# Residual block: group norm, two quantised 3x3 convolutions, batch norms, skip

A Trainium2 kernel in raw Bass, and a series of changes to it. Each change is traced through the code, then its result is given.

The kernel group-normalises 16 image pairs, runs a 3x3 convolution, batch norm with ReLU, a second 3x3 convolution and batch norm, then adds the skip terms and stores. Each activation is split into a high and a low FP16 part in `split`, made by the scalar and vector engines. TensorE accumulates both parts per round into PSUM banks chosen by `bank_of`, four rounds per pair and phase. The scalar engine evacuates the rounds into `slots`, overwriting the pair's input there, while the vector engine builds the batch statistics and later the outputs. The engines are ordered by hand with semaphores such as `hi_ready`, `lo_ready`, `round_done`, `evacuated`, `first_affine_ready` and `stored`.

## The inputs

The reference program's inputs, by name, type and shape:

~~~text
x: float32 [32, 64, 56, 56]
L0_conv_w1: float32 [64, 64, 3, 3]
L0_conv_b1: float32 [64]
L0_conv_gamma1: float32 [64]
L0_conv_beta1: float32 [64]
L0_conv_w2: float32 [64, 64, 3, 3]
L0_conv_b2: float32 [64]
L0_conv_gamma2: float32 [64]
L0_conv_beta2: float32 [64]
~~~

## The kernel

This version passes the check below. Parts that the changes do not touch are left out, as marked.

~~~python
from contextlib import ExitStack
import concourse.bass as bass
from concourse import mybir
F32 = mybir.dt.float32
F16 = mybir.dt.float16
BF16 = mybir.dt.bfloat16
U32 = mybir.dt.uint32
ALU = mybir.AluOpType
ACT = mybir.ActivationFunctionType
AX = mybir.AxisListType
P = 128
GN_EPS = 1e-5
BN_EPS = 1e-5
QMAX = 127.0
ROUND = 12582912.0
GN_SCALE = 512.0
GN_GAIN = GN_SCALE * 2.0 ** 0.5
BN_SCALE = 64.0
def conv_block_kernel(nc, x, w1, b1, g1, be1, w2, b2, g2, be2, out):
    NIMG, C, H, W = x.shape
    assert C == 64 and H == 56 and W == 56 and NIMG == 32
    NP = NIMG // 2
    PIX = H * W
    J = H // 2
    KB = J + 1
    AREA = 2 * KB * W
    RB = 7
    CH = RB * W
    NQ = J // RB
    NT = C * 9
    RES = 13
    SPILL = NP - RES
    LEAD = 2
    NJ = 2
    NPC = 5
    BUF = (0, 1, 2, 1)
    GN_CHUNK = 8 * W
    NGN = PIX // GN_CHUNK
    PAIR2 = [*range(SPILL, NP), *range(SPILL)]
    SLOT2 = [t + SPILL if t < RES - SPILL else t - (RES - SPILL) for t in range(NP)]
    IN_PSUM = 1
    AGAIN = (7,)
    RELOADED = {NP - 2: 4, NP - 1: 5}
# ... lines 44 to 46 left out
    SLOT3 = [None if u == IN_PSUM or u in AGAIN else SLOT2[ORDER3[RELOADED.get(u, u)]] for u in range(NP)]
    FREE = SLOT2[NP - 1]
    TWO_PASS = (0, 4, 5, 6)
    RING = [u for u in range(NP) if u not in TWO_PASS]
    CUTS0 = [0, CH, 2 * CH, 4 * CH, 6 * CH, PIX]
    PARTS0 = len(CUTS0) - 1
    STORES = [PARTS0, 2, 2, 2, 2, 2, 2, 2, 1, 1, 1, 1, 1, 1, 2, 4]
    STRIP = AREA - PIX
    EARLY = RES * STRIP
    IN_STRIPS = 4
    CUTS2 = {u: (0, EARLY if u == IN_STRIPS else PIX // 2, PIX) for u in TWO_PASS}
    ACT_MADE = [*((t, j) for t in range(3) for j in range(1, 4)), (4, None)]
    SUMMED = [(4, 0), (4, 2), (4, 3)] + [(t, q) for t in range(5, 13) for q in (1, 0, 2, 3)] + [(13, 0), (13, 2), (14, 0), (14, 2), (15, 0)]
    BN_PLAN = {4: [(0, 0)], 5: [(0, 1), (0, 2)], 6: [(0, 3), (1, 0)], 7: [(1, 1), (1, 2)], 8: [(1, 3), (2, 0)],
               9: [(2, 1), (2, 2)], 10: [(2, 3), (3, 0)], 11: [(3, 1), (3, 2)], 12: [(3, 3)],
               14: [(4, 1), (13, 1), (13, 3), (14, 1)], 15: [(14, 3), (15, 1), (15, 2), (15, 3)]}
    BN_ORDER = [[r for t in sorted(BN_PLAN) for r in BN_PLAN[t]], [(t, q) for t in range(NP) for q in range(NQ)]]
    BN_GROUPS = ((16, 23, 24), (16, 32, 48, 60, 63, 64))
    assert sorted([*SUMMED, *BN_ORDER[0]]) == BN_ORDER[1]
    SPILL_AT = (6, 8, 10)
    LOAD_BEHIND = {0: (5,), 1: (6,), 2: (7, 8), 3: (9, 10), 4: (11,), 5: (12,)}
    with ExitStack() as ctx:
        def sb(name, shape, dt):
            return ctx.enter_context(nc.sbuf_tensor(name, shape, dt))
        def psum(name, shape, dt):
            return ctx.enter_context(nc.psum_tensor(name, shape, dt))
        def sem(name):
            return ctx.enter_context(nc.semaphore(name))
        y1_spill = nc.dram_tensor("y1_spill", [SPILL, P, AREA], F32, kind="Internal").ap()
        y2_spill = nc.dram_tensor("y2_spill", [SPILL - 1, P, PIX], F32, kind="Internal").ap()
# ... lines 77 to 128 left out
        bn_tup = sb("bn_tup", [P, 4 * 2 * NQ, 6], F32)
        bn_mv = sb("bn_mv", [P, 2], F32)
        bn_acc = [sb(f"bn_acc{n}", [P, 2], F32) for n in (1, 2)]
        bn_w = sb("bn_w", [P, 2, 12], F32)
        bn_affine = sb("bn_affine", [P, 2, 2], F32)
        bn_sd = sb("bn_sd", [P, 2], F32)
        again_w = sb("again_w", [P, 3 + len(AGAIN)], F32)
        conv_ps = psum("conv_ps", [P, NQ, 2, 512], F32)
        stat_ps = conv_ps[:, NQ - 1, 0]
        wt_ps = conv_ps[:, NQ - 1, 1].bitcast(BF16)
        weights_loaded = [sem(f"weights_loaded{n}") for n in (1, 2)]
        params_loaded = sem("params_loaded")
        consts_set = sem("consts_set")
# ... lines 142 to 164 left out
        gn_pool = sem("gn_pool")
        gn_scale_ready = sem("gn_scale_ready")
        gn_coef_ready = sem("gn_coef_ready")
        act_ready = sem("act_ready")
        direct_act = [sem(f"direct_act{n}") for n in (1, 2)]
        hi_ready = [sem(f"hi_ready{n}") for n in (1, 2)]
        lo_ready = [sem(f"lo_ready{n}") for n in (1, 2)]
        round_done = [sem(f"round_done{n}") for n in (1, 2)]
        evacuated = [sem(f"evacuated{n}") for n in (1, 2)]
        bn_seen = [sem(f"bn_seen{n}") for n in (1, 2)]
        squared = sem("squared")
        half_taken = sem("half_taken")
        half_seen = sem("half_seen")
# ... lines 178 to 186 left out
        y1_loaded = [sem(f"y1_loaded{n}") for n in range(SPILL)]
        y2_spilled = [sem(f"y2_spilled{n}") for n in range(SPILL - 1)]
        strips_loaded = sem("strips_loaded")
        y2_loaded = [sem(f"y2_loaded{n}") for n in range(SPILL - 1)]
        skip_coef = sem("skip_coef")
        again_coef = sem("again_coef")
        x3_loaded = [sem(f"x3_loaded{u}") for u in range(NP)]
        first_affine_ready = sem("first_affine_ready")
        two_affine_ready = sem("two_affine_ready")
        diag_clear = sem("diag_clear")
        skip_diag_ready = sem("skip_diag_ready")
        scale_diag_ready = sem("scale_diag_ready")
        part_diag_ready = sem("part_diag_ready")
# ... lines 200 to 215 left out
        A1, B1, A2, B2 = bn_w[:, 0, 8:9], bn_w[:, 0, 9:10], bn_w[:, 1, 8:9], bn_w[:, 1, 9:10]
        def pair_view(t, i):
            return t[2 * i:2 * i + 2].rearrange("n c h w -> (n c) (h w)")
        def piece(ap, ph, j):
            flat = lambda a: a.rearrange("p s r w -> p s (r w)")
            if ph == 0:
                v = ap[:, 0:2 * (J - 1) * W].rearrange("p (s r w) -> p s r w", s=2, w=W)
                first, stop = ((0, 10), (10, 17), (17, 24), (24, J - 1))[j]
                return [flat(v[:, :, first:stop])] + ([ap[:, 2 * (J - 1) * W:PIX]] if j == 3 else [])
            v = ap.rearrange("p (s r w) -> p s r w", s=2, w=W)
            first, stop = ((0, 9), (9, 16), (16, 23), (23, KB))[j]
            return [flat(v[:, :, first:stop])]
        def whole(ap, ph):
            return ap[:, 0:PIX] if ph == 0 else ap
        def slot_of(ph, t):
            return slots[:, (t % RES) if ph == 0 else SLOT2[t]]
        def hi_of(t):
            return split[:, t % 2, 0]
        def lo_of(t):
            return split[:, t % 2, 1]
        def round_rows(slot, ph, q):
            if ph == 0:
                v = slot.rearrange("p (s m) -> p s m", s=2)[:, :, W:]
            else:
                v = slot[:, 0:PIX].rearrange("p (s m) -> p s m", s=2)
            return v[:, :, q * CH:(q + 1) * CH]
        def slot3(u):
            return slots[:, SLOT3[u]]
# ... lines 244 to 253 left out
        def bank_of(ph, t, q, a):
            if (ph, t, q) == (1, NP - 1, NQ - 1):
                return conv_ps[:, NQ - 1, a]
            return conv_ps[:, BUF[q], a]
        def rounds_of(ap, first, stop):
            return ap.rearrange("p (s m) -> p s m", s=2)[:, :, first * CH:stop * CH]
        def banked(ap, u, k):
            if u == IN_PSUM or u in AGAIN:
                return rounds_of(ap, k, k + 1)
            return ap[:, 2 * k * CH:2 * (k + 1) * CH].rearrange("p (s m) -> p s m", s=2)
        def sums_in(k):
            return conv_ps[:, k, :, 0:CH]
        def out_of(u):
            return x3[u] if u == IN_PSUM or u in AGAIN else slot3(u)[:, 0:PIX]
        def again_sums1(q):
            return conv_ps[:, 0, :, 0:CH + W] if q == 0 else sums_in(q)
        def again_rows2(ap, q):
            v = ap.rearrange("p (s r m) -> p s r m", s=2, m=W)
            first = 0 if q == 0 else RB * q + 1
            return v[:, :, first:RB * q + RB + 1].rearrange("p s r m -> p s (r m)")
        def half_of(u, k):
            return slice(CUTS2[u][k], CUTS2[u][k + 1])
        def strips(ap):
            return ap.rearrange("p (s m) -> p s m", s=RES)
        def nth(u, k):
            return NQ * RING.index(u) + k + 1
        def first_two(u):
            return PARTS0 + 2 * (TWO_PASS.index(u) - 1)
# ... lines 282 to 286 left out
        def _(sp):
# ... lines 288 to 290 left out
            def load_in_quarters(t):
                n = PIX // 4
                for k in range(4):
                    sp.dma_start(slots[:, t, k * n:(k + 1) * n], pair_view(x, t)[:, k * n:(k + 1) * n]).then_inc(x_loaded[t], 16)
# ... lines 295 to 327 left out
            def load(u):
                first = EARLY if u == IN_STRIPS else 0
                sp.dma_start(x3[u][:, first:], pair_view(x, PAIR3[u])[:, first:]).then_inc(x3_loaded[u], 16)
            def wait_stored(u):
                sp.wait_ge(stored[u], 16 * STORES[u])
            def wait_out(u):
                if u in TWO_PASS:
                    sp.wait_ge(two_out, first_two(u) + 2)
                else:
                    sp.wait_ge(ring_out, nth(u, NQ - 1))
            sp.wait_ge(evacuated[1], NQ * (2 * SPILL + 1))
            sp.wait_ge(lo_ready[1], NQ)
            load(7)
            sp.wait_ge(lo_ready[1], NQ * NP)
            load(0)
            sp.dma_start(slots[:, :, PIX:AREA], strips(pair_view(x, PAIR3[IN_STRIPS])[:, 0:EARLY])).then_inc(strips_loaded, 16)
            sp.wait_ge(round_done[1], NQ * (NP - 1))
            load(1)
            sp.wait_ge(round_done[1], NQ * NP)
            load(2)
            def store_first():
                for k in range(PARTS0):
                    cols = slice(CUTS0[k], CUTS0[k + 1])
                    sp.wait_ge(two_out, k + 1)
                    sp.dma_start(pair_view(out, PAIR3[0])[:, cols], out_of(0)[:, cols]).then_inc(stored[0], 16)
                    sp.dma_start(x3[3][:, cols], pair_view(x, PAIR3[3])[:, cols]).then_inc(x3_loaded[3], 16)
            def store_half(u, k):
                cols = half_of(u, k)
                sp.wait_ge(two_out, first_two(u) + k + 1)
                sp.dma_start(pair_view(out, PAIR3[u])[:, cols], out_of(u)[:, cols]).then_inc(stored[u], 16)
            def reload_sums(n):
                u = NP - 2 + n
                wait_stored(RELOADED[u])
                sp.wait_ge(y2_spilled[n], 16)
                sp.dma_start(slot3(u)[:, 0:PIX], y2_spill[n]).then_inc(y2_loaded[n], 16)
            def store_ring(u):
                n = NQ // STORES[u]
                for first in range(0, NQ, n):
                    sp.wait_ge(ring_out, nth(u, first + n - 1))
                    if u == IN_PSUM or u in AGAIN:
                        view = lambda ap: rounds_of(ap, first, first + n)
                    else:
                        view = lambda ap: ap[:, 2 * first * CH:2 * (first + n) * CH]
                    sp.dma_start(view(pair_view(out, PAIR3[u])), view(out_of(u))).then_inc(stored[u], 16)
            store_first()
            store_ring(1)
# ... lines 374 to 386 left out
            load(9)
            store_half(5, 0)
            store_half(5, 1)
            wait_out(5)
            load(10)
            reload_sums(0)
            store_half(6, 0)
            store_half(6, 1)
            wait_out(6)
            load(11)
            reload_sums(1)
            store_ring(7)
            wait_out(7)
            load(12)
            load(13)
            store_ring(8)
            wait_out(8)
            load(15)
            wait_stored(7)
# ... lines 406 to 411 left out
        def _(pool):
# ... lines 413 to 435 left out
            STEPS = 7
# ... lines 437 to 483 left out
        def _(sc):
# ... lines 485 to 489 left out
            def affine(ph, t):
                if ph == 0:
                    return ACT.Identity, gn_b_all[:, t:t + 1], gn_s_all[:, t:t + 1]
                return ACT.Relu, B1, A1
            def wait_source(ph, t):
                if ph == 0:
                    sc.wait_ge(gn_coef_ready, t + 1)
                elif t >= NP - SPILL:
                    sc.wait_ge(y1_loaded[t - (NP - SPILL)], 16)
                else:
                    sc.wait_ge(halo_done, 32 * (PAIR2[t] + 1))
            def hi_whole(ph, t):
                func, bias, scale = affine(ph, t)
                wait_source(ph, t)
                nc.scalar.activation(whole(hi_of(t), ph), whole(slot_of(ph, t), ph), func, bias=bias,
                                     scale=scale).then_inc(hi_ready[ph], NQ)
            def hi_piece(ph, t, j):
                func, bias, scale = affine(ph, t)
                if j == 0:
                    wait_source(ph, t)
                for h, a in zip(piece(hi_of(t), ph, j), piece(slot_of(ph, t), ph, j)):
                    ins = nc.scalar.activation(h, a, func, bias=bias, scale=scale)
                ins.then_inc(hi_ready[ph], 1)
            def hi_and_act(t, j):
                hi_piece(0, t, j)
                func, bias, scale = affine(0, t)
                for a in piece(slot_of(0, t), 0, j):
                    ins = nc.scalar.activation(a, a, func, bias=bias, scale=scale)
                ins.then_inc(act_ready, 1)
            def act_whole(t):
                func, bias, scale = affine(0, t)
                a = whole(slot_of(0, t), 0)
                nc.scalar.activation(a, a, func, bias=bias, scale=scale).then_inc(act_ready, 1)
            def evacuate(ph, t, q):
                sc.wait_ge(round_done[ph], NQ * t + q + 1)
                if ph == 1 and q == 0 and t < 2:
                    if t == 0:
                        sc.wait_ge(hi_ready[1], NQ)
                        sc.wait_ge(direct_act[1], NQ)
                    else:
                        sc.wait_ge(lo_ready[1], 2 * NQ)
                dst = round_rows(slot_of(ph, t), ph, q)
                src, bias, scale = conv_ps[:, BUF[q], :, 0:CH], par[:, 3 * ph:3 * ph + 1], evac_scale[:, ph:ph + 1]
                total = None
                if ph == 0 and (t, q) in SUMMED:
                    n = SUMMED.index((t, q))
                    total = ysums[:, 0, n:n + 1]
                if (ph, t, q) == (0, NP - 1, NQ - 1):
                    nc.scalar.activation(dst[:, 1], src[:, 1], ACT.Identity, bias=bias, scale=scale).then_inc(half_taken, 1)
                    sc.wait_ge(half_seen, 1)
                    dst, src = dst[:, 0], src[:, 0]
                nc.scalar.activation(dst, src, ACT.Identity, bias=bias, scale=scale, accum_out=total).then_inc(evacuated[ph], 1)
            def sum_squares(t, q):
                if (t, q) in SUMMED:
# ... lines 544 to 546 left out
                    nc.scalar.activation(squares[n % 2], conv_ps[:, BUF[q], :, 0:CH], ACT.Square, bias=par[:, 0:1],
                                         scale=evac_scale[:, 0:1], accum_out=ysums[:, 1, n:n + 1]).then_inc(squared, 1)
            def weight_round(n):
                sc.wait_ge(inverse_ready, n + 1)
                nc.scalar.activation(wraw[n], wraw[n], ACT.Identity, bias=pos_round,
                                     scale=wstat[0:C, n + 2:n + 3]).then_inc(rounded, 1)
# ... lines 553 to 557 left out
            def gn_sqrt(t):
                sc.wait_ge(gn_var_ready, t + 1)
                nc.scalar.activation(gn_sd[:, :], gn_tmp[:, t % 2, 2:3], ACT.Sqrt).then_inc(gn_sd_ready, 1)
# ... lines 561 to 623 left out
            def bn_sqrt(ph):
                sc.wait_ge(bn_var_ready[ph], 1)
                nc.scalar.activation(bn_sd[:, ph:ph + 1], bn_w[:, ph, 3:4], ACT.Sqrt, scale=-1.0).then_inc(bn_sd_ready[ph], 1)
            bn_sqrt(0)
            sc.wait_ge(bn_coef_ready[0], 1)
# ... lines 629 to 641 left out
                    hi_whole(1, t + 1)
                    for q in range(3):
                        evacuate(1, t, q)
            bn_sqrt(1)
            def first_affine(k):
                y = out_of(0)[:, CUTS0[k]:CUTS0[k + 1]]
                nc.scalar.activation(y, y, ACT.Identity, bias=skip_b[:, PAIR3[0]:PAIR3[0] + 1],
                                     scale=A2).then_inc(first_affine_ready, 1)
            def two_affine(u, k):
                y = out_of(u)[:, half_of(u, k)]
                nc.scalar.activation(y, y, ACT.Identity, bias=skip_b[:, PAIR3[u]:PAIR3[u] + 1],
                                     scale=A2).then_inc(two_affine_ready, 1)
            def seed_last(k):
                nc.scalar.activation(sums_in(k), sums_in(k), ACT.Identity, bias=bn_w[:, 1, 11:12],
                                     scale=bn_w[:, 1, 10:11]).then_inc(seeded, 1)
            def seed(u, k):
                if k == 0:
                    sc.wait_ge(x3_loaded[u], 16 * (PARTS0 if u == 3 else 1))
                sc.wait_ge(ring_out, nth(u, k) - NQ)
                i = PAIR3[u]
                nc.scalar.activation(sums_in(k), banked(x3[u], u, k), ACT.Identity, bias=skip_b[:, i:i + 1],
                                     scale=skip_s[:, i:i + 1]).then_inc(seeded, 1)
            def again_affine(r):
                i = PAIR3[AGAIN[r]]
                return again_w[:, 3 + r:4 + r], gn_s_all[:, i:i + 1]
            def make_act1(r):
                bias, scale = again_affine(r)
                sc.wait_ge(again_coef, len(AGAIN))
                sc.wait_ge(x3_loaded[AGAIN[r]], 16)
                sc.wait_ge(ring_out, nth(2, NQ - 1))
                nc.scalar.activation(again_fp32[r], x3[AGAIN[r]], ACT.Identity, bias=bias, scale=scale).then_inc(again_act1, 1)
            def make_hi1(r):
                bias, scale = again_affine(r)
                sc.wait_ge(stored[IN_PSUM], 16 * STORES[IN_PSUM])
                nc.scalar.activation(again1[r][:, 0], x3[AGAIN[r]], ACT.Identity, bias=bias, scale=scale).then_inc(again_hi1, 1)
            def make_act2(r, q):
                sc.wait_ge(again_coef, len(AGAIN) + 2)
                if q == 0:
                    sc.wait_ge(again_lo1, r + 1)
                sc.wait_ge(again_conv1, NQ * r + q + 1)
                src = again_sums1(q)
                nc.scalar.activation(again_rows2(again2[r][:, 0], q), src, ACT.Relu, bias=again_w[:, 1:2],
                                     scale=again_w[:, 0:1]).then_inc(again_hi2, 1)
                nc.scalar.activation(src, src, ACT.Identity, bias=again_w[:, 1:2], scale=again_w[:, 0:1]).then_inc(again_act2, 1)
            def seed_again(r, q):
                sc.wait_ge(again_coef, len(AGAIN) + 3)
                sc.wait_ge(again_conv2, NQ * r + q + 1)
                nc.scalar.activation(sums_in(q), sums_in(q), ACT.Identity, bias=again_w[:, 2:3],
                                     scale=bn_w[:, 1, 10:11]).then_inc(seeded, 1)
            sc.wait_ge(skip_coef, 3)
            first_affine(0)
            first_affine(1)
            sc.wait_ge(last_affine, 1)
            for k in range(3):
                seed_last(k)
                first_affine(k + 2)
            sc.wait_ge(kept_warm, 1)
            seed_last(3)
# ... lines 700 to 720 left out
        def _(dve):
            def chain(semaphore):
                n = 0
                def step(ins):
                    nonlocal n
                    n += 1
                    ins.then_inc(semaphore, 1)
                    dve.wait_ge(semaphore, n)
# ... lines 729 to 731 left out
            def make_identities():
                setup_step(nc.vector.memset(idx[:, 0:1], 0.0))
                for n in (1, 2, 4, 8, 16):
                    setup_step(nc.vector.tensor_scalar(idx[:, n:2 * n], idx[:, 0:n], float(n), None, ALU.add))
                setup_step(nc.vector.transpose(idxt, idx))
                nc.vector.tensor_tensor(eye, idxt, idx, ALU.is_equal).then_inc(eye_made, 1)
                dve.wait_ge(eye_made, 1)
                dve.wait_ge(consts_set, 1)
                nc.vector.tensor_copy(identf[0:32, 0:32], eye[0:32])
                setup_step(nc.vector.tensor_copy(identf[32:C, 32:C], eye[32:C]))
                nc.vector.tensor_copy(identb, identf).then_inc(ident_made, 1)
# ... lines 743 to 765 left out
            def conv1_matrix():
                dve.wait_ge(transposed, 1)
                nc.vector.tensor_copy(wmat[0][:, :, :].rearrange("p t o -> p (t o)"), wt_ps[:, 0:NT]).then_inc(wmat_ready, 1)
            def conv2_matrix():
                dve.wait_ge(transposed, 2)
                nc.vector.tensor_scalar(wmat[1][:, :, :].rearrange("p t o -> p (t o)"), wt_ps[:, 0:NT], pow2[:, 0:1], None,
                                        ALU.mult).then_inc(wmat_ready, 1)
# ... lines 773 to 785 left out
            def gn_aggregate(t):
                m = t % 2
                dve.wait_ge(gn_tuples, t + 1)
                if t >= 2:
                    dve.wait_ge(gn_coef_ready, t - 1)
                nc.vector.bn_aggr(gn_mv[:, m, :], gn_tup[:, m].rearrange("p a b -> p (a b)")).then_inc(gn_aggregated, 1)
                dve.wait_ge(gn_aggregated, t + 1)
                nc.vector.stream_shuffle(gn_swap[:, m, :], gn_mv[:, m, :], [n ^ 1 for n in range(32)]).then_inc(gn_swapped, 1)
            def gn_variance(t):
                m = t % 2
                tmp = lambda c: gn_tmp[:, m, c:c + 1]
                dve.wait_ge(gn_swapped, t + 1)
                nc.vector.tensor_tensor(gn_sum[:, m, :], gn_mv[:, m, :], gn_swap[:, m, :], ALU.add)
                gn_step(nc.vector.tensor_tensor(tmp(0), gn_mv[:, m, 0:1], gn_swap[:, m, 0:1], ALU.subtract))
                gn_step(nc.vector.tensor_scalar(tmp(1), tmp(0), tmp(0), 0.5, ALU.mult, ALU.mult))
                nc.vector.tensor_scalar(tmp(2), gn_sum[:, m, 1:2], tmp(1), 2 * GN_EPS, ALU.add, ALU.add).then_inc(gn_var_ready, 1)
            def gn_coefficients(t):
                m = t % 2
                tmp = lambda c: gn_tmp[:, m, c:c + 1]
                dve.wait_ge(gn_sd_ready, t + 1)
                gn_step(nc.vector.reciprocal(tmp(3), gn_sd[:, :]))
                gn_step(nc.vector.tensor_scalar(tmp(4), tmp(3), tmp(3), tmp(2), ALU.mult, ALU.mult))
                gn_step(nc.vector.tensor_scalar(tmp(5), tmp(4), -0.5 * GN_GAIN, 1.5 * GN_GAIN, ALU.mult, ALU.add))
                gn_step(nc.vector.tensor_tensor(gn_s_all[:, t:t + 1], tmp(5), tmp(3), ALU.mult))
                nc.vector.tensor_scalar(gn_b_all[:, t:t + 1], gn_s_all[:, t:t + 1], gn_sum[:, m, 0:1], -0.5, ALU.mult,
                                        ALU.mult).then_inc(gn_coef_ready, 1)
            acted = [0, 0]
            def apart(ph, t, j):
                return (t < 2 and j == 0) if ph == 0 else t == 0
            def area_of(ph, t, j):
                if apart(ph, t, j):
                    return slots[:, RES - 1] if ph == 0 else xa
                return slot_of(ph, t)
            def act(ph, t, j=None):
                scale, bias = (gn_s_all[:, t:t + 1], gn_b_all[:, t:t + 1]) if ph == 0 else (A1, B1)
                views = lambda ap: [whole(ap, ph)] if j is None else piece(ap, ph, j)
                if not apart(ph, t, j):
                    dve.wait_ge(hi_ready[ph], NQ * t + (NQ if j is None else j + 1))
                elif ph == 0:
                    dve.wait_ge(gn_coef_ready, t + 1)
                for a, s in zip(views(area_of(ph, t, j)), views(slot_of(ph, t))):
                    ins = nc.vector.tensor_scalar(a, s, scale, bias, ALU.mult, ALU.add)
                ins.then_inc(direct_act[ph], 1)
                acted[ph] += 1
            def lo(ph, t, j=None):
                views = lambda ap: [whole(ap, ph)] if j is None else piece(ap, ph, j)
                dve.wait_ge(hi_ready[ph], NQ * t + (NQ if j is None else j + 1))
                made = (t, j) if (t, j) in ACT_MADE else (t, None)
                if ph == 0 and made in ACT_MADE:
                    dve.wait_ge(act_ready, ACT_MADE.index(made) + 1)
                else:
                    dve.wait_ge(direct_act[ph], acted[ph])
                for a, h, l in zip(views(area_of(ph, t, j)), views(hi_of(t)), views(lo_of(t))):
                    if ph == 0:
                        ins = nc.vector.tensor_tensor(l, a, h, ALU.subtract)
                    else:
                        ins = nc.vector.scalar_tensor_tensor(out=l, in0=a, scalar=0.0, in1=h, op0=ALU.max, op1=ALU.subtract)
                ins.then_inc(lo_ready[ph], NQ if j is None else 1)
            def act_and_lo(ph, t, j=None):
                act(ph, t, j)
                lo(ph, t, j)
# ... lines 847 to 874 left out
            def bn_accumulate(ph, first, stop, raw):
# ... lines 876 to 888 left out
                nc.vector.scalar_tensor_tensor(out=bn_acc[ph][:, :], in0=bn_mv[:, :], scalar=float(stop - first),
                                               in1=bn_acc[ph][:, :], op0=ALU.mult, op1=ALU.add).then_inc(bn_sums[ph], 1)
                dve.wait_ge(bn_sums[ph], BN_GROUPS[ph].index(stop) + 1)
            def bn_add_summed():
                step = bn_steps[0]
                dve.wait_ge(evacuated[0], NQ * (NP - 1) + 1)
                dve.wait_ge(squared, len(SUMMED))
                step(nc.vector.tensor_reduce(ytotal, ysums, AX.X, ALU.add))
                step(nc.vector.scalar_tensor_tensor(out=bn_acc[0][:, :], in0=ytotal, scalar=0.5 / CH, in1=bn_acc[0][:, :],
                                                    op0=ALU.mult, op1=ALU.add))
            def bn_coefficients(ph):
                step = chain(bn_chain[ph])
                v = lambda c: bn_w[:, ph, c:c + 1]
                mean, neg_mean, neg_var, root = v(0), v(4), v(3), v(5)
                half_gamma, beta = bn_affine[:, ph, 0:1], bn_affine[:, ph, 1:2]
                dve.wait_ge(bn_combined[ph], 1)
                step(nc.vector.tensor_copy(bn_w[:, ph, 0:2], combined_ps))
                step(nc.vector.scalar_tensor_tensor(out=v(2), in0=mean, scalar=mean, in1=v(1), op0=ALU.mult, op1=ALU.subtract))
                nc.vector.tensor_scalar(neg_var, v(2), 0.0, BN_EPS, ALU.min, ALU.subtract).then_inc(bn_var_ready[ph], 1)
                step(nc.vector.tensor_scalar(neg_mean, mean, -1.0, None, ALU.mult))
                dve.wait_ge(bn_sd_ready[ph], 1)
                step(nc.vector.reciprocal(root, bn_sd[:, ph:ph + 1]))
                nc.vector.tensor_tensor(v(7), root, half_gamma, ALU.mult)
                step(nc.vector.scalar_tensor_tensor(out=v(6), in0=root, scalar=root, in1=neg_var, op0=ALU.mult, op1=ALU.mult))
                step(nc.vector.scalar_tensor_tensor(out=v(8), in0=v(6), scalar=3.0, in1=v(7), op0=ALU.add, op1=ALU.mult))
                shift = nc.vector.scalar_tensor_tensor(out=v(9), in0=v(8), scalar=neg_mean, in1=beta, op0=ALU.mult, op1=ALU.add)
                if ph == 0:
                    shift.then_inc(bn_coef_ready[0], 1)
                else:
                    nc.vector.tensor_scalar(v(10), v(8), evac_scale[:, 1:2], None, ALU.mult)
                    step(shift)
                    nc.vector.tensor_scalar(skip_b[:, :], gn_b_all[:, :], v(9), None, ALU.add).then_inc(skip_coef, 1)
                    dve.wait_ge(skip_coef, 3)
                    nc.vector.tensor_scalar(again_w[:, 2:3], v(8), par[:, 3:4], v(9), ALU.mult, ALU.add).then_inc(again_coef, 1)
                    i = PAIR3[IN_PSUM]
                    nc.vector.tensor_scalar(v(11), v(8), par[:, 3:4], skip_b[:, i:i + 1], ALU.mult, ALU.add).then_inc(last_affine, 1)
            def skip_coefficients():
                for r, u in enumerate(AGAIN):
                    i = PAIR3[u]
                    nc.vector.tensor_copy(again_w[:, 3 + r:4 + r], gn_b_all[:, i:i + 1]).then_inc(again_coef, 1)
                nc.vector.tensor_scalar(again_w[:, 0:1], A1, evac_scale[:, 0:1], None, ALU.mult).then_inc(again_coef, 1)
                nc.vector.tensor_scalar(again_w[:, 1:2], A1, par[:, 0:1], B1, ALU.mult, ALU.add).then_inc(again_coef, 1)
                dve.wait_ge(again_coef, len(AGAIN))
                nc.vector.tensor_scalar(skip_s[:, :], gn_s_all[:, :], 1.0 / GN_SCALE, None, ALU.mult).then_inc(skip_coef, 1)
                nc.vector.tensor_scalar(gn_b_all[:, :], gn_b_all[:, :], 1.0 / GN_SCALE, None, ALU.mult).then_inc(skip_coef, 1)
                dve.wait_ge(skip_coef, 2)
            make_identities()
            for n in range(2):
                setup_step(nc.vector.memset(bn_acc[n][:, :], 0.0))
            gn_stats(0, 0, 4)
            weight_absmax(0)
            gn_stats(0, 4, 6)
            weight_scale(0)
            gn_stats(0, 6, NGN)
            gn_aggregate(0)
            gn_variance(0)
            gn_coefficients(0)
            conv1_matrix()
            act(0, 0, 0)
            lo(0, 0, 0)
            gn_stats(1, 0, 3)
            lo(0, 0, 1)
            gn_stats(1, 3, 5)
            lo(0, 0, 2)
# ... lines 953 to 1004 left out
                else:
                    bn_stats(0, *BN_PLAN.get(t, ()))
                if t + 1 < NP:
                    act_and_lo(0, t + 1)
            bn_coefficients(0)
            dve.wait_ge(bn_coef_ready[0], 1)
            act(1, 0, 0)
            act(1, 0, 1)
            lo(1, 0, 0)
            act(1, 0, 2)
            lo(1, 0, 1)
            act(1, 0, 3)
            lo(1, 0, 2)
# ... lines 1018 to 1034 left out
            def in_two(u, cols):
                xs, y = x3[u][:, cols], out_of(u)[:, cols]
                return (slots[:, :, PIX:AREA], strips(y)) if u == IN_STRIPS and cols.start == 0 else (xs, y)
            def sum_and_add(u, cols, affine_ready, n):
                xs, y = in_two(u, cols)
                dve.wait_ge(affine_ready, n)
                nc.vector.scalar_tensor_tensor(out=y, in0=xs, scalar=skip_s[:, PAIR3[u]:PAIR3[u] + 1], in1=y, op0=ALU.mult,
                                               op1=ALU.add).then_inc(two_summed, 1)
            def relu_and_add(u, cols, n):
                xs, y = in_two(u, cols)
                dve.wait_ge(two_summed, n)
                nc.vector.scalar_tensor_tensor(out=y, in0=y, scalar=0.0, in1=xs, op0=ALU.max, op1=ALU.add).then_inc(two_out, 1)
# ... lines 1047 to 1057 left out
            def finish(u, k):
                dve.wait_ge(skip_added, nth(u, k))
                nc.vector.scalar_tensor_tensor(out=banked(out_of(u), u, k), in0=sums_in(k), scalar=0.0, in1=banked(x3[u], u, k),
                                               op0=ALU.max, op1=ALU.add).then_inc(ring_out, 1)
            def again_low1(r):
                dve.wait_ge(again_act1, r + 1)
                dve.wait_ge(again_hi1, r + 1)
                nc.vector.tensor_tensor(again1[r][:, 1], again_fp32[r], again1[r][:, 0], ALU.subtract).then_inc(again_lo1, 1)
# ... lines 1066 to 1068 left out
                nc.vector.scalar_tensor_tensor(out=again_rows2(again2[r][:, 1], q), in0=again_sums1(q), scalar=0.0,
                                               in1=again_rows2(again2[r][:, 0], q), op0=ALU.max,
                                               op1=ALU.subtract).then_inc(again_lo2, 1)
            dve.wait_ge(x3_loaded[0], 16)
            for k in range(PARTS0):
                cols = slice(CUTS0[k], CUTS0[k + 1])
                sum_and_add(0, cols, first_affine_ready, k + 1)
                relu_and_add(0, cols, k + 1)
            for u in (1, 2, 3):
                dve.wait_ge(x3_loaded[u], 16 * (PARTS0 if u == 3 else 1))
                for k in range(NQ):
                    finish(u, k)
            again_low1(0)
# ... lines 1082 to 1106 left out
        def _(pe):
            def keep_warm(n, count):
                for _ in range(count):
                    nc.tensor.matmul(conv_ps[:, 0, 0, 0:CH], wmat[n][:, 0:2, :].rearrange("p t o -> p (t o)"),
                                     wmat[n][:, :, :].rearrange("p t o -> p (t o)")[:, 0:CH], start=True, stop=True)
            def spread_absmax(n):
                pe.wait_ge(absmax_ready, n + 1)
                nc.tensor.transpose(spread_ps, wabsb, identf).then_inc(absmax_spread, 1)
            def weight_transposes(n):
                for tap in range(9):
                    if tap in (0, 5):
                        pe.wait_ge(quantised, 2 * n + (1 if tap == 0 else 2))
                    for h in range(2):
                        mm = nc.tensor.transpose(wt_ps[C * h:C * h + C, tap * C:tap * C + C], wq[n][:, tap, :], identb)
                mm.then_inc(transposed, 1)
            TAPS = ((1, 1), (1, 0), (1, 2), (0, 1), (0, 0), (0, 2), (2, 1), (2, 0), (2, 2))
            def one_tile(ph, t, n, part, q, a, b, last):
                ky, kx = TAPS[n]
                src = part[C * a:C * a + C, t % 2]
                bank = bank_of(ph, t, q, a)[C * b:C * b + C, 0:CH].rearrange("p (r w) -> p r w", w=W)
                w0, w1 = max(0, 1 - kx), min(W, W + 1 - kx)
                lhs = wmat[ph][C * a:C * a + C, ky * 3 + kx, :]
                half = b if ph == 0 else a
                r0 = 1 if half == 0 and q == 0 and ky == 0 else 0
                r1 = RB - 1 if half == 1 and q == NQ - 1 and ky == 2 else RB
                if ph == 0:
                    rows = src[:, 0:PIX].rearrange("p (r w) -> p r w", w=W)
                    top = J * b + RB * q + ky - 1
                else:
                    rows = src.rearrange("p (s r w) -> p s r w", s=2, w=W)[:, b]
                    top = RB * q + ky
                    if half == 0 and q == NQ - 1 and ky == 2:
                        nc.tensor.matmul(bank[:, RB - 1, w0:w1], lhs, rows[:, 0, w0 + kx - 1:w1 + kx - 1], start=False, stop=False)
                        r1 = RB - 1
                return nc.tensor.matmul(bank[:, r0:r1, w0:w1], lhs, rows[:, top + r0:top + r1, w0 + kx - 1:w1 + kx - 1],
                                        start=n == 0 and part is hi_all, stop=last)
            hi_all, lo_all = split[:, :, 0], split[:, :, 1]
            def conv(ph, t, pieced=False, after=None):
                for q in range(NQ):
                    if q == 3 and (ph, t) == (1, NP - 1):
                        pe.wait_ge(bn_combined[0], 1)
                    elif q == 3:
                        pe.wait_ge(evacuated[ph], t * NQ + 2)
                    elif t >= 1:
                        pe.wait_ge(evacuated[ph], t * NQ + (-3, 0, -1)[q])
                    earlier = (t, 1) if q == 3 else (t - 1, (0, 3, 2)[q])
                    if ph == 0 and earlier in SUMMED:
                        pe.wait_ge(squared, SUMMED.index(earlier) + 1)
                    for part, ready in ((hi_all, hi_ready), (lo_all, lo_ready)):
                        if pieced:
                            pe.wait_ge(ready[ph], NQ * t + q + 1)
                        elif q == 0:
                            pe.wait_ge(ready[ph], t * NQ + NQ)
                        for n in range(9):
                            for a in range(2):
                                for b in range(2):
                                    mm = one_tile(ph, t, n, part, q, a, b, n == 8 and part is lo_all)
                    mm.then_inc(round_done[ph], 1)
                    if after and q in after:
                        after[q]()
            pe.wait_ge(ident_made, 1)
            pe.wait_ge(consts_set, 7)
            spread_absmax(0)
            keep_warm(1, 10)
            pe.wait_ge(qscale_ready, 1)
            pe.wait_ge(params_loaded, 6 * 16)
            nc.tensor.transpose(params_ps, par_rows[0:6], identf[0:6, 0:6]).then_inc(params_spread, 1)
            weight_transposes(0)
            keep_warm(1, 2)
            pe.wait_ge(wmat_ready, 1)
            for t in range(NPC):
                conv(0, t, True)
            for t in range(NPC, NP - 4):
                conv(0, t)
            conv(0, NP - 4, False, {2: lambda: spread_absmax(1)})
            conv(0, NP - 3)
            conv(0, NP - 2, False, {2: lambda: weight_transposes(1)})
            conv(0, NP - 1)
            def bn_combine(ph):
                pe.wait_ge(averages_made, 8)
                pe.wait_ge(bn_sums[ph], len(BN_GROUPS[ph]) - 1)
                if ph == 1:
                    pe.wait_ge(bn_seen[1], NQ * NP)
                nc.tensor.matmul(combined_ps, bn_avg[:, :], bn_acc[ph][:, :], start=ph == 0, stop=False, skip_group_check=ph == 1)
                pe.wait_ge(bn_sums[ph], len(BN_GROUPS[ph]))
                nc.tensor.matmul(combined_ps, bn_avg[:, :], bn_mv[:, :], start=False, stop=True,
                                 skip_group_check=ph == 1).then_inc(bn_combined[ph], 1)
            pe.wait_ge(evacuated[0], NQ * NP - 3)
            pe.wait_ge(squared, len(SUMMED))
            pe.wait_ge(wmat_ready, 2)
            keep_warm(1, 16)
            bn_combine(0)
            keep_warm(1, 18)
            pe.wait_ge(evacuated[0], NQ * NP)
            conv(1, 0, True)
            conv(1, 1, True)
            for t in range(2, NP):
                conv(1, t)
            bn_combine(1)
            pe.wait_ge(bn_sums[1], len(BN_GROUPS[1]))
            for _ in range(40):
                mm = nc.tensor.matmul(conv_ps[:, NQ - 1, 1, CH + 8:512], wmat[1][:, 0:2, :].rearrange("p t o -> p (t o)"),
                                      wmat[1][:, :, :].rearrange("p t o -> p (t o)")[:, 0:512 - CH - 8], start=False, stop=True,
                                      skip_group_check=True)
            mm.then_inc(kept_warm, 1)
            def add_skip(u):
                pe.wait_ge(skip_diag_ready, 2)
                pe.wait_ge(x3_loaded[u], 16)
                for k in range(NQ):
                    pe.wait_ge(seeded, nth(u, k))
                    xs = banked(x3[u], u, k)
                    for h in range(2):
                        mm = nc.tensor.matmul(sums_in(k)[:, h], skip_diag, xs[:, h], start=False, stop=True, skip_group_check=True)
                    mm.then_inc(skip_added, 1)
            def add_sums(u):
                pe.wait_ge(scale_diag_ready, 2)
# ... lines 1223 to 1303 left out
_INS = ['x', 'L0_conv_w1', 'L0_conv_b1', 'L0_conv_gamma1', 'L0_conv_beta1',
        'L0_conv_w2', 'L0_conv_b2', 'L0_conv_gamma2', 'L0_conv_beta2']
def kernel(**inputs):
# ... lines 1307 to 1312 left out
    for name in _INS:
        a = _np.ascontiguousarray(inputs[name])
        arrays[f"in_{name}_dram"] = a
        args.append(nc.dram_tensor(f"in_{name}_dram", a.shape, _mybir.dt.from_np(a.dtype), kind="ExternalInput").ap())
    shape = inputs["x"].shape
    args.append(nc.dram_tensor("out_0_dram", shape, _mybir.dt.float32, kind="ExternalOutput").ap())
# ... lines 1319 to 1322 left out
~~~

## The check

Each version is built for the chip and then run in the instruction-level simulator with its race detector on. The run must end, and the outputs must be finite and agree with the reference within bounds. A version can fail by a data race (a PSUM bank conflict among them), a semaphore race, a deadlock, NaN or inf, wrong values, a read of memory that it has not written, or a refusal by the build. The simulator fills memory that was never written with NaN and refuses most reads of bytes that still belong to an earlier tile.

## Change 1, to the kernel above

This one passes the check and is taken as given; a later change starts from it.

~~~diff
--- before.py
+++ after.py
@@ -50,7 +50,7 @@
     RING = [u for u in range(NP) if u not in TWO_PASS]
     CUTS0 = [0, CH, 2 * CH, 4 * CH, 6 * CH, PIX]
     PARTS0 = len(CUTS0) - 1
-    STORES = [PARTS0, 2, 2, 2, 2, 2, 2, 2, 1, 1, 1, 1, 1, 1, 2, 4]
+    STORES = [PARTS0, 2, 2, 2, 2, 2, 1, 1, 1, 1, 1, 1, 1, 1, 1, 1]
     STRIP = AREA - PIX
     EARLY = RES * STRIP
     IN_STRIPS = 4
@@ -132,7 +132,7 @@
         bn_w = sb("bn_w", [P, 2, 12], F32)
         bn_affine = sb("bn_affine", [P, 2, 2], F32)
         bn_sd = sb("bn_sd", [P, 2], F32)
-        again_w = sb("again_w", [P, 3 + len(AGAIN)], F32)
+        again_w = sb("again_w", [P, 3 + len(AGAIN) + 2], F32)
         conv_ps = psum("conv_ps", [P, NQ, 2, 512], F32)
         stat_ps = conv_ps[:, NQ - 1, 0]
         wt_ps = conv_ps[:, NQ - 1, 1].bitcast(BF16)
@@ -190,6 +190,8 @@
         y2_loaded = [sem(f"y2_loaded{n}") for n in range(SPILL - 1)]
         skip_coef = sem("skip_coef")
         again_coef = sem("again_coef")
+        first_shift = sem("first_shift")
+        first_moved = sem("first_moved")
         x3_loaded = [sem(f"x3_loaded{u}") for u in range(NP)]
         first_affine_ready = sem("first_affine_ready")
         two_affine_ready = sem("two_affine_ready")
@@ -229,6 +231,7 @@
             return ap[:, 0:PIX] if ph == 0 else ap
         def slot_of(ph, t):
             return slots[:, (t % RES) if ph == 0 else SLOT2[t]]
+        first_beta, first_b = (again_w[:, 3 + len(AGAIN) + n:4 + len(AGAIN) + n] for n in range(2))
         def hi_of(t):
             return split[:, t % 2, 0]
         def lo_of(t):
@@ -355,6 +358,9 @@
                 cols = half_of(u, k)
                 sp.wait_ge(two_out, first_two(u) + k + 1)
                 sp.dma_start(pair_view(out, PAIR3[u])[:, cols], out_of(u)[:, cols]).then_inc(stored[u], 16)
+            def store_whole(u):
+                wait_out(u)
+                sp.dma_start(pair_view(out, PAIR3[u]), out_of(u)).then_inc(stored[u], 16)
             def reload_sums(n):
                 u = NP - 2 + n
                 wait_stored(RELOADED[u])
@@ -390,13 +396,10 @@
             wait_out(5)
             load(10)
             reload_sums(0)
-            store_half(6, 0)
-            store_half(6, 1)
-            wait_out(6)
+            store_whole(6)
             load(11)
             reload_sums(1)
-            store_ring(7)
-            wait_out(7)
+            store_whole(7)
             load(12)
             load(13)
             store_ring(8)
@@ -645,8 +648,7 @@
             bn_sqrt(1)
             def first_affine(k):
                 y = out_of(0)[:, CUTS0[k]:CUTS0[k + 1]]
-                nc.scalar.activation(y, y, ACT.Identity, bias=skip_b[:, PAIR3[0]:PAIR3[0] + 1],
-                                     scale=A2).then_inc(first_affine_ready, 1)
+                nc.scalar.activation(y, y, ACT.Identity, bias=first_b, scale=A2).then_inc(first_affine_ready, 1)
             def two_affine(u, k):
                 y = out_of(u)[:, half_of(u, k)]
                 nc.scalar.activation(y, y, ACT.Identity, bias=skip_b[:, PAIR3[u]:PAIR3[u] + 1],
@@ -688,9 +690,9 @@
                 sc.wait_ge(again_conv2, NQ * r + q + 1)
                 nc.scalar.activation(sums_in(q), sums_in(q), ACT.Identity, bias=again_w[:, 2:3],
                                      scale=bn_w[:, 1, 10:11]).then_inc(seeded, 1)
+            sc.wait_ge(first_shift, 2)
+            first_affine(1)
             sc.wait_ge(skip_coef, 3)
-            first_affine(0)
-            first_affine(1)
             sc.wait_ge(last_affine, 1)
             for k in range(3):
                 seed_last(k)
@@ -911,10 +913,16 @@
                 nc.vector.tensor_tensor(v(7), root, half_gamma, ALU.mult)
                 step(nc.vector.scalar_tensor_tensor(out=v(6), in0=root, scalar=root, in1=neg_var, op0=ALU.mult, op1=ALU.mult))
                 step(nc.vector.scalar_tensor_tensor(out=v(8), in0=v(6), scalar=3.0, in1=v(7), op0=ALU.add, op1=ALU.mult))
+                if ph == 1:
+                    nc.vector.scalar_tensor_tensor(out=first_b, in0=v(8), scalar=neg_mean, in1=first_beta, op0=ALU.mult,
+                                                   op1=ALU.add).then_inc(first_shift, 1)
                 shift = nc.vector.scalar_tensor_tensor(out=v(9), in0=v(8), scalar=neg_mean, in1=beta, op0=ALU.mult, op1=ALU.add)
                 if ph == 0:
                     shift.then_inc(bn_coef_ready[0], 1)
                 else:
+                    dve.wait_ge(first_shift, 2)
+                    y = out_of(0)[:, 0:CUTS0[1]]
+                    nc.vector.tensor_scalar(y, y, A2, first_b, ALU.mult, ALU.add).then_inc(first_moved, 1)
                     nc.vector.tensor_scalar(v(10), v(8), evac_scale[:, 1:2], None, ALU.mult)
                     step(shift)
                     nc.vector.tensor_scalar(skip_b[:, :], gn_b_all[:, :], v(9), None, ALU.add).then_inc(skip_coef, 1)
@@ -932,6 +940,8 @@
                 nc.vector.tensor_scalar(skip_s[:, :], gn_s_all[:, :], 1.0 / GN_SCALE, None, ALU.mult).then_inc(skip_coef, 1)
                 nc.vector.tensor_scalar(gn_b_all[:, :], gn_b_all[:, :], 1.0 / GN_SCALE, None, ALU.mult).then_inc(skip_coef, 1)
                 dve.wait_ge(skip_coef, 2)
+                i = PAIR3[0]
+                nc.vector.tensor_tensor(first_beta, bn_affine[:, 1, 1:2], gn_b_all[:, i:i + 1], ALU.add).then_inc(first_shift, 1)
             make_identities()
             for n in range(2):
                 setup_step(nc.vector.memset(bn_acc[n][:, :], 0.0))
@@ -1072,7 +1082,10 @@
             dve.wait_ge(x3_loaded[0], 16)
             for k in range(PARTS0):
                 cols = slice(CUTS0[k], CUTS0[k + 1])
-                sum_and_add(0, cols, first_affine_ready, k + 1)
+                if k == 0:
+                    sum_and_add(0, cols, first_moved, 1)
+                else:
+                    sum_and_add(0, cols, first_affine_ready, k)
                 relu_and_add(0, cols, k + 1)
             for u in (1, 2, 3):
                 dve.wait_ge(x3_loaded[u], 16 * (PARTS0 if u == 3 else 1))
~~~

## Change 2, to the kernel above

~~~diff
--- before.py
+++ after.py
@@ -508,6 +508,8 @@
                 if j == 0:
                     wait_source(ph, t)
                 for h, a in zip(piece(hi_of(t), ph, j), piece(slot_of(ph, t), ph, j)):
+                    if (t, j) == (0, 0):
+                        h, a = h[:, 0], a[:, 0]
                     ins = nc.scalar.activation(h, a, func, bias=bias, scale=scale)
                 ins.then_inc(hi_ready[ph], 1)
             def hi_and_act(t, j):
@@ -525,7 +527,7 @@
                 if ph == 1 and q == 0 and t < 2:
                     if t == 0:
                         sc.wait_ge(hi_ready[1], NQ)
-                        sc.wait_ge(direct_act[1], NQ)
+                        sc.wait_ge(direct_act[1], NQ + 1)
                     else:
                         sc.wait_ge(lo_ready[1], 2 * NQ)
                 dst = round_rows(slot_of(ph, t), ph, q)
~~~

The change makes `hi_piece` handle only index 0 of the half axis when `(t, j)` is `(0, 0)`, and raises one `direct_act[1]` wait in `evacuate` to `NQ + 1`. Two things are to be checked: whether both halves of the first piece of `hi_of(0)` are written before `conv` reads them, and whether `direct_act[1]` can reach `NQ + 1` without that evacuation having run.

In phase 0 `piece(ap, 0, 0)` takes rows 0 to 9 of each 27-row half, which are image rows 0 to 9 and 27 to 36. `hi_piece` writes this piece of `hi_of(0)`, that is `split[:, 0, 0]`, and then adds one to `hi_ready[0]`. With `h, a = h[:, 0], a[:, 0]` it writes rows 0 to 9 only. The diff hands rows 27 to 36 to no other instruction, yet the increment still comes.

Two readers pass on that count of 1. In `conv(0, 0, True)` the first tap with `b` = 1 has `top = J * b + RB * q + ky - 1` = 28 and streams rows 28 to 34 of `hi_all`. `lo(0, 0, 0)` subtracts the whole first piece of `hi_of(t)`, rows 27 to 36 included. Both read bytes of `split` that have not been written.

For `direct_act[1]`, `act(1, 0, j)` supplies four increments, and a fifth needs `act` on pair 1. That wait belongs to phase 1, so the unwritten rows are met first. On a chip they would bring stale values into the convolution.

Verdict: it reads memory that it has not written, or goes out of bounds.

Result: the version read memory that it had not written, or went out of bounds.

~~~text
RuntimeError: Attempt to read data for sbuf tensor split (id: 7) accessed memory that's uninitialized
~~~

## Change 3, on top of change 1

This one passes the check and is taken as given; later changes start from it.

~~~diff
--- before.py
+++ after.py
@@ -61,7 +61,7 @@
                9: [(2, 1), (2, 2)], 10: [(2, 3), (3, 0)], 11: [(3, 1), (3, 2)], 12: [(3, 3)],
                14: [(4, 1), (13, 1), (13, 3), (14, 1)], 15: [(14, 3), (15, 1), (15, 2), (15, 3)]}
     BN_ORDER = [[r for t in sorted(BN_PLAN) for r in BN_PLAN[t]], [(t, q) for t in range(NP) for q in range(NQ)]]
-    BN_GROUPS = ((16, 23, 24), (16, 32, 48, 60, 63, 64))
+    BN_GROUPS = ((16, 22, 23, 24), (16, 32, 48, 60, 63, 64))
     assert sorted([*SUMMED, *BN_ORDER[0]]) == BN_ORDER[1]
     SPILL_AT = (6, 8, 10)
     LOAD_BEHIND = {0: (5,), 1: (6,), 2: (7, 8), 3: (9, 10), 4: (11,), 5: (12,)}
~~~

## Change 4, on top of change 3

~~~diff
--- before.py
+++ after.py
@@ -168,6 +168,7 @@
         act_ready = sem("act_ready")
         direct_act = [sem(f"direct_act{n}") for n in (1, 2)]
         hi_ready = [sem(f"hi_ready{n}") for n in (1, 2)]
+        first_hi = [sem(f"first_hi{n}") for n in (1, 2)]
         lo_ready = [sem(f"lo_ready{n}") for n in (1, 2)]
         round_done = [sem(f"round_done{n}") for n in (1, 2)]
         evacuated = [sem(f"evacuated{n}") for n in (1, 2)]
@@ -222,7 +223,7 @@
             flat = lambda a: a.rearrange("p s r w -> p s (r w)")
             if ph == 0:
                 v = ap[:, 0:2 * (J - 1) * W].rearrange("p (s r w) -> p s r w", s=2, w=W)
-                first, stop = ((0, 10), (10, 17), (17, 24), (24, J - 1))[j]
+                first, stop = ((0, 9), (9, 16), (16, 23), (23, J - 1))[j]
                 return [flat(v[:, :, first:stop])] + ([ap[:, 2 * (J - 1) * W:PIX]] if j == 3 else [])
             v = ap.rearrange("p (s r w) -> p s r w", s=2, w=W)
             first, stop = ((0, 9), (9, 16), (16, 23), (23, KB))[j]
@@ -511,6 +512,8 @@
                 if j == 0:
                     wait_source(ph, t)
                 for h, a in zip(piece(hi_of(t), ph, j), piece(slot_of(ph, t), ph, j)):
+                    if (t, j) == (0, 0):
+                        h, a = h[:, 0], a[:, 0]
                     ins = nc.scalar.activation(h, a, func, bias=bias, scale=scale)
                 ins.then_inc(hi_ready[ph], 1)
             def hi_and_act(t, j):
@@ -528,7 +531,7 @@
                 if ph == 1 and q == 0 and t < 2:
                     if t == 0:
                         sc.wait_ge(hi_ready[1], NQ)
-                        sc.wait_ge(direct_act[1], NQ)
+                        sc.wait_ge(direct_act[1], NQ + 1)
                     else:
                         sc.wait_ge(lo_ready[1], 2 * NQ)
                 dst = round_rows(slot_of(ph, t), ph, q)
@@ -829,7 +832,21 @@
                     ins = nc.vector.tensor_scalar(a, s, scale, bias, ALU.mult, ALU.add)
                 ins.then_inc(direct_act[ph], 1)
                 acted[ph] += 1
+            def first_hi_half(ph):
+                halves_of = lambda ap: (piece(ap, ph, 0)[0][:, 0], piece(ap, ph, 0)[0][:, 1])
+                ys, his, areas = halves_of(slot_of(ph, 0)), halves_of(hi_of(0)), halves_of(area_of(ph, 0, 0))
+                if ph == 0:
+                    dve.wait_ge(gn_coef_ready, 1)
+                    nc.vector.tensor_scalar(his[1], ys[1], gn_s_all[:, 0:1], gn_b_all[:, 0:1], ALU.mult, ALU.add).then_inc(first_hi[0], 1)
+                    return
+                nc.vector.tensor_scalar(areas[1], ys[1], A1, B1, ALU.mult, ALU.add).then_inc(direct_act[1], 1)
+                dve.wait_ge(direct_act[1], 1)
+                nc.vector.tensor_scalar(his[1], areas[1], 0.0, None, ALU.max).then_inc(first_hi[1], 1)
+                nc.vector.tensor_scalar(areas[0], ys[0], A1, B1, ALU.mult, ALU.add).then_inc(direct_act[1], 1)
+                acted[1] += 2
             def lo(ph, t, j=None):
+                if (t, j) == (0, 0):
+                    dve.wait_ge(first_hi[ph], 1)
                 views = lambda ap: [whole(ap, ph)] if j is None else piece(ap, ph, j)
                 dve.wait_ge(hi_ready[ph], NQ * t + (NQ if j is None else j + 1))
                 made = (t, j) if (t, j) in ACT_MADE else (t, None)
@@ -953,6 +970,7 @@
             gn_aggregate(0)
             gn_variance(0)
             gn_coefficients(0)
+            first_hi_half(0)
             conv1_matrix()
             act(0, 0, 0)
             lo(0, 0, 0)
@@ -1018,7 +1036,7 @@
                     act_and_lo(0, t + 1)
             bn_coefficients(0)
             dve.wait_ge(bn_coef_ready[0], 1)
-            act(1, 0, 0)
+            first_hi_half(1)
             act(1, 0, 1)
             lo(1, 0, 0)
             act(1, 0, 2)
@@ -1154,13 +1172,36 @@
                 return nc.tensor.matmul(bank[:, r0:r1, w0:w1], lhs, rows[:, top + r0:top + r1, w0 + kx - 1:w1 + kx - 1],
                                         start=n == 0 and part is hi_all, stop=last)
             hi_all, lo_all = split[:, :, 0], split[:, :, 1]
+            def taps(ph, t, q, part):
+                for n in range(9):
+                    for a in range(2):
+                        for b in range(2):
+                            mm = one_tile(ph, t, n, part, q, a, b, n == 8 and part is lo_all)
+                return mm
+            def first_conv(ph):
+                def high(q):
+                    if q == 3:
+                        pe.wait_ge(evacuated[ph], 2)
+                    pe.wait_ge(hi_ready[ph], q + 1)
+                    taps(ph, 0, q, hi_all)
+                def low(q):
+                    pe.wait_ge(lo_ready[ph], q + 1)
+                    taps(ph, 0, q, lo_all).then_inc(round_done[ph], 1)
+                pe.wait_ge(first_hi[ph], 1)
+                high(0)
+                high(1)
+                low(0)
+                low(1)
+                for q in (2, 3):
+                    high(q)
+                    low(q)
             def conv(ph, t, pieced=False, after=None):
                 for q in range(NQ):
                     if q == 3 and (ph, t) == (1, NP - 1):
                         pe.wait_ge(bn_combined[0], 1)
                     elif q == 3:
                         pe.wait_ge(evacuated[ph], t * NQ + 2)
-                    elif t >= 1:
+                    else:
                         pe.wait_ge(evacuated[ph], t * NQ + (-3, 0, -1)[q])
                     earlier = (t, 1) if q == 3 else (t - 1, (0, 3, 2)[q])
                     if ph == 0 and earlier in SUMMED:
@@ -1170,10 +1211,7 @@
                             pe.wait_ge(ready[ph], NQ * t + q + 1)
                         elif q == 0:
                             pe.wait_ge(ready[ph], t * NQ + NQ)
-                        for n in range(9):
-                            for a in range(2):
-                                for b in range(2):
-                                    mm = one_tile(ph, t, n, part, q, a, b, n == 8 and part is lo_all)
+                        mm = taps(ph, t, q, part)
                     mm.then_inc(round_done[ph], 1)
                     if after and q in after:
                         after[q]()
@@ -1187,7 +1225,8 @@
             weight_transposes(0)
             keep_warm(1, 2)
             pe.wait_ge(wmat_ready, 1)
-            for t in range(NPC):
+            first_conv(0)
+            for t in range(1, NPC):
                 conv(0, t, True)
             for t in range(NPC, NP - 4):
                 conv(0, t)
@@ -1211,7 +1250,7 @@
             bn_combine(0)
             keep_warm(1, 18)
             pe.wait_ge(evacuated[0], NQ * NP)
-            conv(1, 0, True)
+            first_conv(1)
             conv(1, 1, True)
             for t in range(2, NP):
                 conv(1, t)
~~~

The change moves the phase-0 `piece` boundaries, gives half of the first high piece to the vector engine, and has `first_conv` run two high passes before the low ones. Two things are to be checked: whether `lo` has read every row of `slots` that `evacuate(0, t, q)` overwrites, and whether `hi_ready` and `first_hi` cover every row that `high(q)` reads.

`round_rows` for phase 0 views a slot as two halves of 29 rows and skips the first row, so `evacuate(0, 0, 0)` overwrites rows 1 to 7 and 30 to 36. It waits for `round_done[0]` at 1, which `low(0)` raises after `lo_ready[0]` at 1, the increment of `lo(0, 0, 0)`. With the new boundaries piece 0 is rows 0 to 8 and 27 to 35, and piece 1 is rows 9 to 15 and 36 to 42.

Row 36 therefore belongs to `lo(0, 0, 1)`. For that piece `area_of` is the slot itself, and the vector engine reads it after `lo(0, 0, 0)` and `gn_stats(1, 0, 3)`. `high(1)` brings in only `hi_ready[0]` at 2, which says nothing about that read. The scalar engine's write to row 36 of `slots` and the vector engine's read are unordered: a data race, and `lo` can subtract from convolution output.

At the second place, `high(0)` reads rows 0 to 7 and 27 to 35, inside piece 0 and covered by `hi_ready` and `first_hi`. `high(1)` reads rows 6 to 14 and 34 to 42, inside pieces 0 and 1. The race is on `slots`.

Verdict: it fails with a data race.

Result: the version failed with a data race.

~~~text
RaceCondition: Single-core race (core 0)
WRITE(slots) without proper synchronization with prior op READ(slots) which is DVE instruction #44, but this WRITE is only synchronized with DVE instructions through #40.
Prior Instruction I-1292 : DVE TensorTensor wait:S[act_ready]>=1 out=[dt.float16@split_set+3752:[[12992, 128], [1512, 2], [1, 392]]] in=[dt.float32@slots_set+504:[[42224, 128], [1512, 2], [1, 392]], dt.float16@split_set+504:[[12992, 128], [1512, 2], [1, 392]]] op=AluOpType.subtract  update:S[lo_ready1]++1
[cut]
~~~

## Change 5, on top of change 3

~~~diff
--- before.py
+++ after.py
@@ -648,7 +648,8 @@
             bn_sqrt(1)
             def first_affine(k):
                 y = out_of(0)[:, CUTS0[k]:CUTS0[k + 1]]
-                nc.scalar.activation(y, y, ACT.Identity, bias=first_b, scale=A2).then_inc(first_affine_ready, 1)
+                nc.scalar.activation(y, y, ACT.Identity, bias=skip_b[:, PAIR3[0]:PAIR3[0] + 1],
+                                     scale=A2).then_inc(first_affine_ready, 1)
             def two_affine(u, k):
                 y = out_of(u)[:, half_of(u, k)]
                 nc.scalar.activation(y, y, ACT.Identity, bias=skip_b[:, PAIR3[u]:PAIR3[u] + 1],
~~~

The change makes `first_affine` take its bias from the pair's column of `skip_b` instead of `first_b`, leaving the surrounding waits as they are. Two things are to be checked: whether `skip_b` is written before `first_affine(1)` reads it under the waits that precede it, and whether that column holds the same shift as the `first_b` used for the first slice.

`skip_b` is written in `bn_coefficients(1)` by `nc.vector.tensor_scalar(skip_b[:, :], gn_b_all[:, :], v(9), None, ALU.add)`, which raises `skip_coef` to 3. Before it the vector engine issues `first_b`, which takes `first_shift` to 2, then the shift `v(9)`, the rewrite of 392 columns of `out_of(0)`, `v(10)`, and the wait inside `step(shift)`. The scalar engine runs `sc.wait_ge(first_shift, 2)`, then `first_affine(1)`, and only afterwards `sc.wait_ge(skip_coef, 3)`.

So the count that releases `first_affine(1)` comes from `first_b`, several vector instructions before `skip_b` exists. The scalar engine then reads column `PAIR3[0]` of `skip_b` as its bias while the vector engine is still on the 392-column rewrite. That column has not been written, and the simulator's fill for such bytes is NaN.

As for the value, `skip_b` holds `v(8)` times `neg_mean`, plus beta, plus the scaled `gn_b_all` entry. `first_b` adds the same three terms through `first_beta`, so the column would agree once written. Slices 2 to 4 come after the `skip_coef` wait; slice 1 reads unwritten memory.

Verdict: it reads memory that it has not written, or goes out of bounds.

Result: the version read memory that it had not written, or went out of bounds.

~~~text
RuntimeError: Attempt to read data for sbuf tensor skip_b (id: 18) accessed memory that's uninitialized
~~~

## Change 6, on top of change 3

~~~diff
--- before.py
+++ after.py
@@ -168,6 +168,7 @@
         act_ready = sem("act_ready")
         direct_act = [sem(f"direct_act{n}") for n in (1, 2)]
         hi_ready = [sem(f"hi_ready{n}") for n in (1, 2)]
+        first_hi = [sem(f"first_hi{n}") for n in (1, 2)]
         lo_ready = [sem(f"lo_ready{n}") for n in (1, 2)]
         round_done = [sem(f"round_done{n}") for n in (1, 2)]
         evacuated = [sem(f"evacuated{n}") for n in (1, 2)]
@@ -511,6 +512,8 @@
                 if j == 0:
                     wait_source(ph, t)
                 for h, a in zip(piece(hi_of(t), ph, j), piece(slot_of(ph, t), ph, j)):
+                    if (t, j) == (0, 0):
+                        h, a = h[:, 0], a[:, 0]
                     ins = nc.scalar.activation(h, a, func, bias=bias, scale=scale)
                 ins.then_inc(hi_ready[ph], 1)
             def hi_and_act(t, j):
@@ -528,7 +531,7 @@
                 if ph == 1 and q == 0 and t < 2:
                     if t == 0:
                         sc.wait_ge(hi_ready[1], NQ)
-                        sc.wait_ge(direct_act[1], NQ)
+                        sc.wait_ge(direct_act[1], NQ + 1)
                     else:
                         sc.wait_ge(lo_ready[1], 2 * NQ)
                 dst = round_rows(slot_of(ph, t), ph, q)
@@ -829,7 +832,21 @@
                     ins = nc.vector.tensor_scalar(a, s, scale, bias, ALU.mult, ALU.add)
                 ins.then_inc(direct_act[ph], 1)
                 acted[ph] += 1
+            def first_hi_half(ph):
+                halves_of = lambda ap: (piece(ap, ph, 0)[0][:, 0], piece(ap, ph, 0)[0][:, 1])
+                ys, his, areas = halves_of(slot_of(ph, 0)), halves_of(hi_of(0)), halves_of(area_of(ph, 0, 0))
+                if ph == 0:
+                    dve.wait_ge(gn_coef_ready, 1)
+                    nc.vector.tensor_scalar(his[1], ys[1], gn_s_all[:, 0:1], gn_b_all[:, 0:1], ALU.mult, ALU.add).then_inc(first_hi[0], 1)
+                    return
+                nc.vector.tensor_scalar(areas[1], ys[1], A1, B1, ALU.mult, ALU.add).then_inc(direct_act[1], 1)
+                dve.wait_ge(direct_act[1], 1)
+                nc.vector.tensor_scalar(his[1], areas[1], 0.0, None, ALU.max).then_inc(first_hi[1], 1)
+                nc.vector.tensor_scalar(areas[0], ys[0], A1, B1, ALU.mult, ALU.add).then_inc(direct_act[1], 1)
+                acted[1] += 2
             def lo(ph, t, j=None):
+                if (t, j) == (0, 0):
+                    dve.wait_ge(first_hi[ph], 1)
                 views = lambda ap: [whole(ap, ph)] if j is None else piece(ap, ph, j)
                 dve.wait_ge(hi_ready[ph], NQ * t + (NQ if j is None else j + 1))
                 made = (t, j) if (t, j) in ACT_MADE else (t, None)
@@ -953,6 +970,7 @@
             gn_aggregate(0)
             gn_variance(0)
             gn_coefficients(0)
+            first_hi_half(0)
             conv1_matrix()
             act(0, 0, 0)
             lo(0, 0, 0)
@@ -1018,7 +1036,7 @@
                     act_and_lo(0, t + 1)
             bn_coefficients(0)
             dve.wait_ge(bn_coef_ready[0], 1)
-            act(1, 0, 0)
+            first_hi_half(1)
             act(1, 0, 1)
             lo(1, 0, 0)
             act(1, 0, 2)
@@ -1154,13 +1172,36 @@
                 return nc.tensor.matmul(bank[:, r0:r1, w0:w1], lhs, rows[:, top + r0:top + r1, w0 + kx - 1:w1 + kx - 1],
                                         start=n == 0 and part is hi_all, stop=last)
             hi_all, lo_all = split[:, :, 0], split[:, :, 1]
+            def taps(ph, t, q, part):
+                for n in range(9):
+                    for a in range(2):
+                        for b in range(2):
+                            mm = one_tile(ph, t, n, part, q, a, b, n == 8 and part is lo_all)
+                return mm
+            def first_conv(ph):
+                def high(q):
+                    if q == 3:
+                        pe.wait_ge(evacuated[ph], 2)
+                    pe.wait_ge(hi_ready[ph], q + 1)
+                    taps(ph, 0, q, hi_all)
+                def low(q):
+                    pe.wait_ge(lo_ready[ph], q + 1)
+                    taps(ph, 0, q, lo_all).then_inc(round_done[ph], 1)
+                pe.wait_ge(first_hi[ph], 1)
+                high(0)
+                high(1)
+                low(0)
+                low(1)
+                for q in (2, 3):
+                    high(q)
+                    low(q)
             def conv(ph, t, pieced=False, after=None):
                 for q in range(NQ):
                     if q == 3 and (ph, t) == (1, NP - 1):
                         pe.wait_ge(bn_combined[0], 1)
                     elif q == 3:
                         pe.wait_ge(evacuated[ph], t * NQ + 2)
-                    elif t >= 1:
+                    else:
                         pe.wait_ge(evacuated[ph], t * NQ + (-3, 0, -1)[q])
                     earlier = (t, 1) if q == 3 else (t - 1, (0, 3, 2)[q])
                     if ph == 0 and earlier in SUMMED:
@@ -1168,6 +1209,8 @@
                     for part, ready in ((hi_all, hi_ready), (lo_all, lo_ready)):
                         if pieced:
                             pe.wait_ge(ready[ph], NQ * t + q + 1)
+                            if (t, q) == (0, 0):
+                                pe.wait_ge(first_hi[ph], 1)
                         elif q == 0:
                             pe.wait_ge(ready[ph], t * NQ + NQ)
                         for n in range(9):
@@ -1187,7 +1230,8 @@
             weight_transposes(0)
             keep_warm(1, 2)
             pe.wait_ge(wmat_ready, 1)
-            for t in range(NPC):
+            first_conv(0)
+            for t in range(1, NPC):
                 conv(0, t, True)
             for t in range(NPC, NP - 4):
                 conv(0, t)
@@ -1211,7 +1255,7 @@
             bn_combine(0)
             keep_warm(1, 18)
             pe.wait_ge(evacuated[0], NQ * NP)
-            conv(1, 0, True)
+            first_conv(1)
             conv(1, 1, True)
             for t in range(2, NP):
                 conv(1, t)
~~~

The change gives half of the first high piece to the vector engine and has `first_conv` run two high passes before the low ones, with the `piece` boundaries kept. Two things are to be checked: whether `lo` has read every row of `slots` that `evacuate(0, 0, q)` overwrites under the new order, and whether `direct_act[1]` reaches `NQ + 1` only after the last phase-1 read of pair 0's slot.

The phase-0 pieces are rows 0 to 9, 10 to 16, 17 to 23 and 24 to 26 of each 27-row half, with rows 54 and 55 in the last. `evacuate(0, 0, q)` overwrites rows 1 to 7 and 30 to 36 for `q` = 0, then 8 to 14 and 37 to 43, then 15 to 21 and 44 to 50, then 22 to 28 and 51 on. Pieces 0 to `q` reach rows 9 and 36, then 16 and 43, then 23 and 50, then the end. `low(q)` waits for `lo_ready` at `q + 1` before raising `round_done`, in the order 0 to 3, so each overwritten row has been read. `high(0)` and `high(1)` use bank pairs 0 and 1, and `high(3)` waits for round 1's evacuation.

In phase 1 `first_hi_half(1)` adds two to `direct_act[1]`, and `act(1, 0, 1)`, `act(1, 0, 2)` and `act(1, 0, 3)` add three: five, `NQ + 1`. Each increment follows one read of the slot; the results go to `xa`, which `lo` reads instead. The fifth is the vector engine's last slot read, and `hi_ready[1]` at 4 covers the scalar engine's reads.

Verdict: it passes the check.

Result: the version passed the check.
